# Start-up order of both attention passes: the first score and bias add, and the split of the output weight

A Trainium2 kernel in raw Bass, reviewed for correctness before it was run.

## The reference

~~~python
import numpy as np
import jax
import jax.numpy as jnp
def _softmax(x, axis=-1):
    return jax.nn.softmax(x, axis=axis)
def _gelu(x):
    return jax.nn.gelu(x, approximate=True)
def _silu(x):
    return jax.nn.silu(x)
def _sigmoid(x):
    return jax.nn.sigmoid(x)
def _layernorm(x, axis=-1, eps=1e-05):
    m = jnp.mean(x, axis=axis, keepdims=True)
    v = jnp.var(x, axis=axis, keepdims=True)
    return (x - m) / jnp.sqrt(v + eps)
def _scatter_add(tgt, idx, src, axis=0):
    return tgt.at[idx].add(src)
def _segment_sum(src, seg, n):
    return jax.ops.segment_sum(src, seg, n)
kernel_name = 'mk_adj_resnorm_d2_adj_r2_d04b25'
def setup_inputs(seed: int=0):
    np.random.seed(seed)
    _w = jnp.asarray
    def _rec_inputs():
        import jax
        import jax.numpy as jnp
        _gk = jax.random.key(seed)
        x = -0.0001538 + 1 * jax.random.normal(jax.random.fold_in(_gk, 1), (64, 128, 384), jnp.float32)
        _a = jax.random.bernoulli(jax.random.fold_in(_gk, 2), 0.125, (64, 128, 128))
        _a = jnp.logical_or(_a, jnp.swapaxes(_a, -1, -2))
        _a = jnp.logical_or(_a, jnp.eye(128, dtype=bool))
        _af = _a.astype(jnp.float32)
        _af = _af * jax.random.uniform(jax.random.fold_in(_gk, 3), (64, 128, 128), jnp.float32, 0.05, 4.42607)
        adj = _af
        return (x, adj)
    x, adj = _rec_inputs()
    def _L0_gnn_setup():
        import jax, jax.numpy as jnp
        import numpy as np
        NUM_HEADS = 12
        HIDDEN = 384
        HEAD = HIDDEN // NUM_HEADS
        SCALE = HIDDEN ** (-0.5)
        key = jax.random.key(seed)
        ks = jax.random.split(key, 8)
        B, N = (16, 256)
        std = HIDDEN ** (-0.5)
        return {'x': jax.random.normal(ks[0], (B, N, HIDDEN), dtype=jnp.float32), 'encoding_bias': jax.random.normal(ks[1], (B, N, N), dtype=jnp.float32), 'Wq': jax.random.normal(ks[2], (HIDDEN, HIDDEN), dtype=jnp.float32) * std, 'Wk': jax.random.normal(ks[3], (HIDDEN, HIDDEN), dtype=jnp.float32) * std, 'Wv': jax.random.normal(ks[4], (HIDDEN, HIDDEN), dtype=jnp.float32) * std, 'bv': jax.random.normal(ks[5], (HIDDEN,), dtype=jnp.float32) * 0.01, 'Wo': jax.random.normal(ks[6], (HIDDEN, HIDDEN), dtype=jnp.float32) * std, 'bo': jax.random.normal(ks[7], (HIDDEN,), dtype=jnp.float32) * 0.01}
    _L0_gnn_all = _L0_gnn_setup()
    _L0_gnn_in = {k: v for k, v in _L0_gnn_all.items() if k in ('Wq', 'Wk', 'Wv', 'bv', 'Wo', 'bo')}
    del _L0_gnn_all
    def _L1_gnn_setup():
        import jax, jax.numpy as jnp
        import numpy as np
        D_MODEL = 384
        NHEADS = 8
        D_FF = 1536
        B, N = (8, 512)
        EPS = 1e-06
        def _rmsnorm(x, alpha, gamma):
            x = x * jax.lax.rsqrt(jnp.mean(x * x, axis=-1, keepdims=True) + EPS)
            return alpha * x + gamma
        key = jax.random.key(seed)
        ks = jax.random.split(key, 10)
        d, f = (D_MODEL, D_FF)
        s = 1.0 / np.sqrt(d)
        inp = {'x': jax.random.normal(ks[0], (B, N, d), dtype=jnp.float32), 'attn_bias': jax.random.normal(ks[1], (B, N, N), dtype=jnp.float32), 'wq': jax.random.normal(ks[2], (d, d), dtype=jnp.float32) * s, 'bq': jnp.zeros((d,), jnp.float32), 'wk': jax.random.normal(ks[3], (d, d), dtype=jnp.float32) * s, 'bk': jnp.zeros((d,), jnp.float32), 'wv': jax.random.normal(ks[4], (d, d), dtype=jnp.float32) * s, 'bv': jnp.zeros((d,), jnp.float32), 'wo': jax.random.normal(ks[5], (d, d), dtype=jnp.float32) * s, 'bo': jnp.zeros((d,), jnp.float32), 'w1': jax.random.normal(ks[6], (d, f), dtype=jnp.float32) * s, 'b1': jnp.zeros((f,), jnp.float32), 'w2': jax.random.normal(ks[7], (f, d), dtype=jnp.float32) * (1.0 / np.sqrt(f)), 'b2': jnp.zeros((d,), jnp.float32), 'alpha1': jnp.ones((d,), jnp.float32), 'gamma1': jnp.ones((d,), jnp.float32), 'alpha2': jnp.ones((d,), jnp.float32), 'gamma2': jnp.ones((d,), jnp.float32)}
        return inp
    _L1_gnn_all = _L1_gnn_setup()
    _L1_gnn_in = {k: v for k, v in _L1_gnn_all.items() if k in ('wq', 'bq', 'wk', 'bk', 'wv', 'bv', 'wo', 'bo', 'w1', 'b1', 'w2', 'b2', 'alpha1', 'gamma1', 'alpha2', 'gamma2')}
    del _L1_gnn_all
    return {'x': x, 'adj': adj, 'L0_gnn_Wq': _L0_gnn_in['Wq'], 'L0_gnn_Wk': _L0_gnn_in['Wk'], 'L0_gnn_Wv': _L0_gnn_in['Wv'], 'L0_gnn_bv': _L0_gnn_in['bv'], 'L0_gnn_Wo': _L0_gnn_in['Wo'], 'L0_gnn_bo': _L0_gnn_in['bo'], 'L1_gnn_wq': _L1_gnn_in['wq'], 'L1_gnn_bq': _L1_gnn_in['bq'], 'L1_gnn_wk': _L1_gnn_in['wk'], 'L1_gnn_bk': _L1_gnn_in['bk'], 'L1_gnn_wv': _L1_gnn_in['wv'], 'L1_gnn_bv': _L1_gnn_in['bv'], 'L1_gnn_wo': _L1_gnn_in['wo'], 'L1_gnn_bo': _L1_gnn_in['bo'], 'L1_gnn_w1': _L1_gnn_in['w1'], 'L1_gnn_b1': _L1_gnn_in['b1'], 'L1_gnn_w2': _L1_gnn_in['w2'], 'L1_gnn_b2': _L1_gnn_in['b2'], 'L1_gnn_alpha1': _L1_gnn_in['alpha1'], 'L1_gnn_gamma1': _L1_gnn_in['gamma1'], 'L1_gnn_alpha2': _L1_gnn_in['alpha2'], 'L1_gnn_gamma2': _L1_gnn_in['gamma2']}
def reference(x, adj, L0_gnn_Wq, L0_gnn_Wk, L0_gnn_Wv, L0_gnn_bv, L0_gnn_Wo, L0_gnn_bo, L1_gnn_wq, L1_gnn_bq, L1_gnn_wk, L1_gnn_bk, L1_gnn_wv, L1_gnn_bv, L1_gnn_wo, L1_gnn_bo, L1_gnn_w1, L1_gnn_b1, L1_gnn_w2, L1_gnn_b2, L1_gnn_alpha1, L1_gnn_gamma1, L1_gnn_alpha2, L1_gnn_gamma2):
    import jax
    import jax.numpy as jnp
    def _L0_gnn_ref(x, encoding_bias, Wq, Wk, Wv, bv, Wo, bo):
        import jax, jax.numpy as jnp
        import numpy as np
        NUM_HEADS = 12
        HIDDEN = 384
        HEAD = HIDDEN // NUM_HEADS
        SCALE = HIDDEN ** (-0.5)
        B, N, _ = x.shape
        q = (x @ Wq.T).reshape(B, N, NUM_HEADS, HEAD)
        k = (x @ Wk.T).reshape(B, N, NUM_HEADS, HEAD)
        v = (x @ Wv.T + bv).reshape(B, N, NUM_HEADS, HEAD)
        a = jnp.einsum('bnhd,bmhd->bhnm', q, k) * SCALE + encoding_bias[:, None, :, :]
        pad_mask = jnp.all(a == 0, axis=-1)
        a = jnp.where(pad_mask[..., None], -jnp.inf, a)
        a = jax.nn.softmax(a, axis=-1)
        a = jnp.nan_to_num(a)
        o = jnp.einsum('bhnm,bmhd->bnhd', a, v).reshape(B, N, HIDDEN)
        return o @ Wo.T + bo
    def _L1_gnn_ref(x, attn_bias, wq, bq, wk, bk, wv, bv, wo, bo, w1, b1, w2, b2, alpha1, gamma1, alpha2, gamma2):
        import jax, jax.numpy as jnp
        import numpy as np
        D_MODEL = 384
        NHEADS = 8
        D_FF = 1536
        B, N = (8, 512)
        EPS = 1e-06
        def _rmsnorm(x, alpha, gamma):
            x = x * jax.lax.rsqrt(jnp.mean(x * x, axis=-1, keepdims=True) + EPS)
            return alpha * x + gamma
        b, n, d = x.shape
        h = NHEADS
        dh = d // h
        scaling = dh ** (-0.5)
        def split_heads(t):
            return t.reshape(b, n, h, dh).transpose(0, 2, 1, 3)
        q = split_heads(x @ wq + bq)
        k = split_heads(x @ wk + bk)
        v = split_heads(x @ wv + bv)
        scores = jnp.einsum('bhqd,bhkd->bhqk', q, k) * scaling
        scores = scores + attn_bias[:, None, :, :]
        attn = jax.nn.softmax(scores, axis=-1)
        ctx = jnp.einsum('bhij,bhjd->bhid', attn, v)
        ctx = ctx.transpose(0, 2, 1, 3).reshape(b, n, d)
        attn_out = ctx @ wo + bo
        x = _rmsnorm(x + attn_out, alpha1, gamma1)
        ff = jax.nn.silu(x @ w1 + b1) @ w2 + b2
        x = _rmsnorm(x + ff, alpha2, gamma2)
        return x
    x = _layernorm(x + _L0_gnn_ref(x, adj, L0_gnn_Wq, L0_gnn_Wk, L0_gnn_Wv, L0_gnn_bv, L0_gnn_Wo, L0_gnn_bo), axis=-1)
    x = _layernorm(x + _L1_gnn_ref(x, adj, L1_gnn_wq, L1_gnn_bq, L1_gnn_wk, L1_gnn_bk, L1_gnn_wv, L1_gnn_bv, L1_gnn_wo, L1_gnn_bo, L1_gnn_w1, L1_gnn_b1, L1_gnn_w2, L1_gnn_b2, L1_gnn_alpha1, L1_gnn_gamma1, L1_gnn_alpha2, L1_gnn_gamma2), axis=-1)
    return x
_drawn_inputs = setup_inputs
def setup_inputs(seed=0):
    import zlib
    import numpy as np
    out = dict(_drawn_inputs(seed))
    spreads = {'L1_gnn_bq': (0.0, 0.8),
     'L1_gnn_bk': (0.0, 0.8),
     'L1_gnn_bv': (0.0, 0.1),
     'L1_gnn_bo': (0.0, 0.1),
     'L1_gnn_b1': (0.0, 0.329),
     'L1_gnn_b2': (0.0, 0.1),
     'L1_gnn_alpha1': (1.0, 0.2),
     'L1_gnn_gamma1': (1.0, 0.2),
     'L1_gnn_alpha2': (1.0, 0.2),
     'L1_gnn_gamma2': (1.0, 0.2)}
    factors = {'L0_gnn_bv': 5.101, 'L0_gnn_bo': 5.889}
    for name, (base, spread) in spreads.items():
        noise = np.random.default_rng([zlib.crc32(name.encode()), seed]).standard_normal(out[name].shape)
        drawn = base * np.exp(spread * noise) if base else spread * noise
        out[name] = jnp.asarray(drawn.astype(out[name].dtype))
    for name, factor in factors.items():
        out[name] = (out[name] * factor).astype(out[name].dtype)
    return out
~~~

## The kernel before

This version passed the check below.

Parts that the change does not touch are left out, as marked.

~~~python
from contextlib import ExitStack
import concourse.bass as bass
from concourse import mybir
F32 = mybir.dt.float32
F32R = mybir.dt.float32r
ALU = mybir.AluOpType
ACT = mybir.ActivationFunctionType
AX = mybir.AxisListType
P = 128
D = 384
DC = D // P
G = 4
TOK = G * P
HIGH, LOW = 0, 1
PARTS = [(HIGH, HIGH), (HIGH, LOW), (LOW, HIGH)]
LOWEST = -3.4028234663852886e38
LN_EPS = 1e-5
RMS_EPS = 1e-6
def at_least(eng, sem, value):
    if isinstance(value, int) and value <= 0:
        return
    eng.wait_ge(sem, value)
def at_least_apart(eng, sem, value, passed):
    if isinstance(value, int):
        at_least(eng, sem, value)
    else:
# ... lines 27 to 36 left out
def attention_pass(nc, tag, x_in, xT_in, adj_in, wq_in, wk_in, wv_in, wo_in, bq_in, bk_in, bv_in, bo_in,
                   alpha_in, gamma_in, out, heads, masked,
                   x_nat, x_loaded, x_ahead, ahead, stored, stored_before):
    B = x_in.shape[0]
    TILES = B // G
    DH = D // heads
    SCALE = float(D if masked else DH) ** -0.5
    HB = 4
    NB = heads // HB
    DHP = 32 if DH == 32 else 64
    OC = heads * DHP // P
    HPC = P // DHP
# ... lines 49 to 54 left out
    NBLK = len(blocks)
# ... lines 56 to 62 left out
    rms = alpha_in is not None
    given = xT_in is not None
    XS = 0 if given else DC
    USE = {"X": 0, "K": XS, "Q": XS + DC, "V": XS + 2 * DC}
    USES = XS + 2 * DC + G
    HIGHS = XS + 2 * DC
    XP = 2 if given else 1
    with ExitStack() as ctx:
        def sb(name, shape, dt=F32):
            return ctx.enter_context(nc.sbuf_tensor(f"{tag}_{name}", shape, dt))
        def sem(name):
            return ctx.enter_context(nc.semaphore(f"{tag}_{name}"))
# ... lines 75 to 88 left out
        xT = sb("xT", [P, XP, 2, DC, TOK], F32R)
        if given:
            xT_raw = sb("xT_raw", [P, 2, TOK])
        qT = sb("qT", [P, 2, 2, DC, TOK], F32R)
# ... lines 93 to 101 left out
        row_max = sb("row_max", [P, 2, heads])
        neg_max = sb("neg_max", [P, 2, heads])
        row_abs = sb("row_abs", [P, 2, heads])
        row_sum = sb("row_sum", [P, 2, heads])
        inv_sum = sb("inv_sum", [P, 2, heads])
        weight = sb("weight", [P, 2, heads])
        stats = sb("stats", [P, 6])
        mean_var = sb("mean_var", [P, 2, 2])
        scalars = sb("scalars", [P, 4])
        minus_half = sb("minus_half", [P, 1])
        bank = ctx.enter_context(nc.psum_tensor(f"{tag}_bank", [P, 8, 512], F32))
        s_bank = bank[:, 0:NB, :]
        JB = 7 - NB
        j_bank = bank[:, NB:7, :]
        o_bank = bank[:, 7, :]
        w_loaded = [sem(f"w_loaded{i}") for i in range(4)]
        vectors_loaded = sem("vectors_loaded")
        bias_scaled = sem("bias_scaled")
        blk_zeroed = sem("blk_zeroed")
        zeroed = sem("zeroed")
        const_made = sem("const_made")
        w_high = sem("w_high")
        w_low = sem("w_low")
        xT_staged = [sem(f"xT_staged{i}") for i in range(2)]
        xT_loaded = [sem(f"xT_loaded{i}") for i in range(2)]
        xT_high = sem("xT_high")
        xT_low = sem("xT_low")
        adj_loaded = [sem(f"adj_loaded{i}") for i in range(2)]
        k_blk_loaded = [sem(f"k_blk_loaded{i}") for i in range(2)]
        j_ready = sem("j_ready")
        s_ready = sem("s_ready")
        t_ready = sem("t_ready")
        pv_ready = sem("pv_ready")
        op_ready = sem("op_ready")
        high_done = sem("high_done")
        exp_done = sem("exp_done")
        pT_ready = sem("pT_ready")
        o_high_done = sem("o_high_done")
        j_done = sem("j_done")
        s_read = sem("s_read")
        neg_max_ready = sem("neg_max_ready")
        abs_done = sem("abs_done")
        inv_ready = sem("inv_ready")
        weight_ready = sem("weight_ready")
        o_low_done = sem("o_low_done")
        y_ready = sem("y_ready")
        stats_ready = sem("stats_ready")
        mean_var_ready = sem("mean_var_ready")
        xb_ready = sem("xb_ready")
        probs_ready = sem("probs_ready")
        pool_step = sem("pool_step")
        fin_ready = sem("fin_ready")
        dve_passed, pool_passed, sp_passed = sem("dve_passed"), sem("pool_passed"), sem("sp_passed")
        x_v = x_in.rearrange("(t g) p d -> t p g d", g=G)
        adj_v = adj_in.rearrange("(t g) p k -> t p g k", g=G)
        out_v = out.rearrange("(t g) p d -> t g p d", g=G)
        if given:
            xT_v = xT_in.rearrange("(c p) (t n) -> t p c n", p=P, n=TOK)
        second = scores[:, :, :].rearrange("p h k -> p (h k)") if given else x_nat[:, 1, :, :].rearrange("p g d -> p (g d)")
        stage = [probs[:, :, :, :].rearrange("p a h k -> p (a h k)")[:, 0:DC * D].rearrange("p (c d) -> p c d", c=DC),
                 second[:, 0:DC * D].rearrange("p (c d) -> p c d", c=DC),
                 v[:, :, :, :, :].rearrange("p a g h d -> p (a g h d)")[:, 0:DC * D].rearrange("p (c d) -> p c d", c=DC),
                 pT[:, :, :].rearrange("p h k -> p (h k)")[:, 0:OC * D].rearrange("p (c d) -> p c d", c=OC)]
        FIRST = [("X", c) for c in range(XS)] + [(k, c) for k in "KQ" for c in range(DC)] + [("V", g) for g in range(G)]
        if given:
            EARLY = [[], [], [], []]
            BEFORE = [[("K", 0)], [("K", 2)], [("Q", 1), ("Q", 2)], [("V", 1)]]
            AFTER = [[("K", 1)], [("Q", 0)], [("V", 0)], [("V", 2), ("V", 3)]]
            EXPS = [{"start": 10, "pT": 12}] * G
        else:
            EARLY = [[("X", 0), ("X", 1), ("X", 2)], [], [], []]
            BEFORE = [[], [("K", 2), ("Q", 0)], [("Q", 2), ("V", 0)], [("V", 2)]]
            AFTER = [[("K", 0), ("K", 1)], [("Q", 1)], [("V", 1)], [("V", 3)]]
            EXPS = [{("X", 1): 4, "pT": 8, ("K", 0): 12}, {"start": 5, ("K", 2): 9, "pT": 12},
                    {"start": 5, ("Q", 2): 8, "pT": 12}, {"start": 4, "pT": 12}]
        is_last = lambda t: isinstance(t, int) and t == TILES - 1
        block = ctx.enter_context(nc.Block())
        weights = [(stage[0], wk_in, w_qkv[1], 1.0), (stage[1], wq_in, w_qkv[0], SCALE),
                   (stage[2], wv_in, w_qkv[2], 1.0), (stage[3], wo_in, w_o, 1.0)]
        W_READY = {"K": 1, "Q": 2, "V": 3, "O": 4}
        vectors = [(bv_b, bv_in), (bo_b, bo_in)] + ([(alpha_b, alpha_in), (gamma_b, gamma_in)] if rms else [])
        columns = [(bq_c, bq_in), (bk_c, bk_in)] if biased else []
        n_vectors = len(vectors) + len(columns)
        n_wo = 1 if DHP == DH else heads
        @block.sync
        def _(sp):
            def load_w(i):
                st, w, _, _ = weights[i]
                sp.dma_start(st, w.rearrange("(c p) n -> p c n", p=P)).then_inc(w_loaded[i], 16)
            def load_x(t, p):
                sp.dma_start(x_nat[:, p, :, :], x_v[bass.ds(t, 1)].rearrange("a p g d -> p (a g) d")).then_inc(x_loaded[p], 16)
            def stage_xT(t):
                sp.dma_start(x_nat[:, t, :, :].rearrange("p g d -> p (g d)"),
                             xT_v[t]).then_inc(xT_staged[t], 16)
            def load_xT(t, p, c):
                at_least_apart(sp, xT_low, (t + 2) * DC + c - 1, sp_passed)
                if c == 0:
                    at_least_apart(sp, j_ready, (t + 1) * USES, sp_passed)
                sp.dma_start(xT_raw[:, (p * DC + c) % 2, :], xT_v[bass.ds(t + 2, 1), :, c].rearrange("a p n -> p (a n)")).then_inc(xT_loaded[(p * DC + c) % 2], 16)
            def load_adj(t, p):
                sp.dma_start(adj[:, p, :, :], adj_v[bass.ds(t, 1)].rearrange("a p g d -> p (a g) d")).then_inc(adj_loaded[p], 16)
            def load_k_blk(t, p, g):
                n = t * G + g
                at_least_apart(sp, high_done, t * HIGHS + USE["Q"], sp_passed)
                at_least_apart(sp, j_done, t * USES + USE["Q"], sp_passed)
                at_least_apart(sp, s_ready, (n - 1) * NB, sp_passed)
                if DH == 32:
                    for j in range(HB):
                        r = j * DH
                        sp.dma_start(
                            k_blk[r:r + DH, g % 2, :, :, :].rearrange("p s (c j) k -> p (s c) j k", j=HB)[:, :, j, :].bitcast(F32),
                            kT[r:r + DH, p, :, :, g * P:(g + 1) * P].rearrange("p s c k -> p (s c) k").bitcast(F32),
                        ).then_inc(k_blk_loaded[g % 2], 16)
                else:
                    for i, (c, _, r, rows) in enumerate(blocks):
                        sp.dma_start(k_blk[r:r + rows, g % 2, :, i, :].bitcast(F32),
                                     kT[r:r + rows, p, :, c, g * P:(g + 1) * P].bitcast(F32)).then_inc(k_blk_loaded[g % 2], 16)
            def store(t, g):
                n = t * G + g
                at_least_apart(sp, fin_ready, n + 1, sp_passed)
                sp.dma_start(out_v[bass.ds(t, 1), g].rearrange("a p d -> p (a d)"), o_nat[:, g % 2, :]).then_inc(stored[g % 2], 16)
            load_w(0)
            if given:
                stage_xT(0)
            elif not x_ahead:
                load_x(0, 0)
            load_w(1)
            for dst, src in columns:
                with nc.allow_non_contiguous_dma(reason="bias columns, 384 elements once"):
# ... lines 231 to 234 left out
            load_adj(0, 0)
            if given:
                stage_xT(1)
            if DHP == DH:
# ... lines 239 to 247 left out
            load_k_blk(0, 0, 1)
            if given:
                for i in range(2):
                    sp.wait_ge(xT_low, (i + 1) * DC)
# ... lines 252 to 258 left out
            def tile(t, pair, p):
                for g in range(G):
                    if not (is_last(t) and g >= 2):
                        load_k_blk(t + (g + 2) // G, (p + (g + 2) // G) % 2, (g + 2) % G)
                    if is_last(t) and g == 2:
# ... lines 264 to 266 left out
                        for dst, src, loaded in ahead:
                            sp.dma_start(dst, src).then_inc(loaded, 16)
                    more = not (isinstance(t, int) and t >= TILES - 2)
                    if g < DC and more and given:
                        load_xT(t, p, g)
                    if g == 3 and more:
# ... lines 273 to 277 left out
                    if g >= 2:
                        store(t, g - 2)
                    elif not (isinstance(t, int) and t == 0):
                        store(t - 1, g + 2)
            walk_tiles(sp, TILES, tile)
# ... lines 283 to 285 left out
        def _(pe):
# ... lines 287 to 289 left out
            def have_xT(t):
                if given:
                    at_least(pe, xT_low, (t + 1) * DC)
                else:
# ... lines 294 to 308 left out
                    for k, (c, a, b) in enumerate(todo):
                        mm = pe.matmul(dst, w[:, a, c, i * P:(i + 1) * P], xT[:, p % XP, b, c, :],
                                       start=k == 0, stop=k == len(todo) - 1)
                else:
                    have_xT(t)
                    free_j(t, k_use)
                    todo = [(c, a, b) for c in range(DC) for a, b in PARTS]
                    for k, (c, a, b) in enumerate(todo):
                        mm = pe.matmul(dst[:, 0:D], xT[:, p % XP, a, c, i * P:(i + 1) * P], w_qkv[2][:, b, c, :],
                                       start=k == 0, stop=k == len(todo) - 1)
                mm.then_inc(j_ready, 1)
            def score(t, p, g):
                n = t * G + g
                at_least(pe, k_blk_loaded[g % 2], 16 * (HB if DH == 32 else NBLK) * (t * 2 + g // 2 + 1))
                at_least(pe, j_done, t * USES + USE["V"])
                for b in range(NB):
                    mine = [r for r in runs if r[3] // HB == b]
                    if isinstance(n, int) and n == 1:
                        pe.wait_ge(s_read, b + 1)
                    at_least(pe, pT_ready, (n - 2) * NB + b + 1)
                    for k, (c, i, m, h) in enumerate(mine):
                        for a, part in enumerate(PARTS):
                            col = (h % HB) * P
                            mm = pe.matmul(s_bank[:, b, col:col + m * P], qT[:, p, part[0], c, g * P:(g + 1) * P],
                                           k_blk[:, g % 2, part[1], i:i + m, :],
                                           start=k == 0 and a == 0, stop=k == len(mine) - 1 and a == 2,
                                           skip_group_check=len(mine) > 1)
                    mm.then_inc(s_ready, 1)
            def turn(t, g):
                n = t * G + g
                for q in range(NB):
                    at_least(pe, probs_ready, n * NB + q + 1)
                    at_least(pe, s_read, (min(n + 2, B) if isinstance(n, int) else n + 2) * NB)
                    for j in range(HB):
                        mm = pe.transpose(s_bank[:, q, j * P:(j + 1) * P],
                                          probs[:, g % 2, q * HB + j, :], ident[:, :])
                    mm.then_inc(t_ready, 1)
            def attend(t, p, g):
                n = t * G + g
                at_least(pe, j_done, t * USES + USE["V"] + g + 1)
                at_least(pe, y_ready, n)
                for h in range(heads):
                    if h % HB == 0:
                        at_least(pe, pT_ready, n * NB + h // HB + 1)
                    r = (h % HPC) * DHP
                    c = h // HPC
                    mm = pe.matmul(o_bank[r:r + DHP, c * P:(c + 1) * P], v[:, p, g, h, :], pT[:, h, :],
                                   start=True, stop=True)
                mm.then_inc(pv_ready, 1)
            def output(t, g):
                n = t * G + g
                if isinstance(t, int) and t == 0 and g == 0:
                    pe.wait_ge(w_low, W_READY["O"])
                at_least(pe, o_low_done, n + 1)
                todo = [(c, a, b) for c in range(OC) for a, b in PARTS]
                for k, (c, a, b) in enumerate(todo):
                    mm = pe.matmul(o_bank[:, 0:D], oT[:, a, c, :], w_o[:, b, c, :],
                                   start=k == 0, stop=k == len(todo) - 1)
                mm.then_inc(op_ready, 1)
            pe.wait_ge(const_made, 2)
            for kind, i in FIRST:
                if kind != "X" and i == 0:
                    pe.wait_ge(w_low, W_READY[kind])
                project(0, 0, 0, kind, i)
                if (kind, i) == ("V", 0):
                    score(0, 0, 0)
            def tile(t, pair, p):
                for g in range(G):
                    last = is_last(t)
                    if g < G - 1:
                        score(t, p, g + 1)
                    elif not last:
                        score(t + 1, 1 - p, 0)
                    if not last:
                        for kind, i in EARLY[g]:
                            project(t + 1, pair + p, 1 - p, kind, i)
                    if g > 0:
                        output(t, g - 1)
                    elif not (isinstance(t, int) and t == 0):
                        output(t - 1, G - 1)
                    if not last:
                        for kind, i in BEFORE[g]:
                            project(t + 1, pair + p, 1 - p, kind, i)
                    turn(t, g)
                    if not last:
                        for kind, i in AFTER[g]:
                            project(t + 1, pair + p, 1 - p, kind, i)
                    attend(t, p, g)
            walk_tiles(pe, TILES, tile)
            output(TILES - 1, G - 1)
        @block.scalar
        def _(act):
            def high_w(i):
                st, _, dst, scale = weights[i]
                act.wait_ge(w_loaded[i], 16 * (n_wo if i == 3 else 1))
                act.activation(dst[:, HIGH, :, :], st, ACT.Copy, scale=scale).then_inc(w_high, 1)
            def high(t, p, kind, i):
                at_least(act, j_ready, t * USES + USE[kind] + i + 1)
                src = j_bank[:, (USE[kind] + i) % JB, :]
                if kind == "X":
                    op = act.activation(xT[:, 0, HIGH, i, :], src, ACT.Copy)
                else:
                    dst = (qT if kind == "Q" else kT)[:, p, HIGH, i, :]
                    if biased:
                        op = act.activation(dst, src, ACT.Identity, bias=(bqs_c if kind == "Q" else bk_c)[:, i:i + 1])
                    else:
                        op = act.activation(dst, src, ACT.Copy)
                op.then_inc(high_done, 1)
            def exp(t, g, h):
                n = t * G + g
                if h % HB == 0:
                    at_least(act, neg_max_ready, n * NB + h // HB + 1)
                if h == 0:
                    at_least(act, t_ready, (n - 1) * NB)
                op = act.activation(probs[:, g % 2, h, :], scores[:, h, :], ACT.Exp,
                                    bias=neg_max[:, g % 2, h:h + 1], accum_out=row_sum[:, g % 2, h:h + 1])
                if h % HB == HB - 1:
                    op.then_inc(exp_done, 1)
            def copy_pT(t, g, q):
                n = t * G + g
                at_least(act, t_ready, n * NB + q + 1)
                act.activation(pT[:, q * HB:(q + 1) * HB, :].rearrange("p h k -> p (h k)"),
                               s_bank[:, q, :], ACT.Copy).then_inc(pT_ready, 1)
            def high_o(t, g):
                at_least(act, pv_ready, t * G + g + 1)
                act.activation(oT[:, HIGH, :, :].rearrange("p c k -> p (c k)"), o_bank[:, 0:OC * P],
                               ACT.Copy).then_inc(o_high_done, 1)
            def high_xT(pair, p, c):
                k = p * DC + c
                at_least(act, xT_loaded[k % 2], 16 * (pair * DC + k // 2 + 1))
                act.activation(xT[:, p, HIGH, c, :], xT_raw[:, k % 2, :], ACT.Copy).then_inc(xT_high, 1)
            def high_staged(i, c):
                act.wait_ge(xT_staged[i], 16)
                act.activation(xT[:, i, HIGH, c, :], x_nat[:, i, :, :].rearrange("p g d -> p (g d)")[:, c * TOK:(c + 1) * TOK],
                               ACT.Copy).then_inc(xT_high, 1)
            if given:
                high_w(0)
            for c in range(DC):
                if given:
                    high_staged(0, c)
                else:
                    high(0, 0, "X", c)
            if not given:
                high_w(0)
            high_w(1)
# ... lines 454 to 463 left out
            for c in range(DC):
                if given:
                    high_staged(1, c)
            for h in range(heads):
                exp(0, 0, h)
            def tile(t, pair, p):
                for g in range(G):
# ... lines 471 to 480 left out
                    def highs(uses):
                        for kind, i in uses:
                            if kind != "V" and not last:
                                high(t + 1, 1 - p, kind, i)
                            exps((kind, i))
                    if given and g > 0 and not (isinstance(t, int) and t >= TILES - 2):
                        high_xT(pair, p, g - 1)
                    exps("start")
# ... lines 489 to 496 left out
        def _(dve):
            dve.memset(minus_half[:, :], -0.5).then_inc(zeroed, 1)
            if DHP != DH:
                dve.memset(stage[3], 0.0).then_inc(zeroed, 1)
            def low_w(i):
                st, _, dst, scale = weights[i]
                dve.wait_ge(w_high, i + 1)
# ... lines 504 to 535 left out
                        at_least_apart(dve, s_ready, n * NB + h // HB + 1, dve_passed)
                    op = dve.tensor_tensor_reduce(out=scores[:, h, :], in0=s_bank[:, h // HB, (h % HB) * P:(h % HB + 1) * P],
                                                  in1=adj[:, p, g, :], scale=1.0, scalar=LOWEST, op0=ALU.add,
                                                  op1=ALU.max, accum_out=row_max[:, g % 2, h:h + 1])
                    if h % HB == HB - 1:
                        op.then_inc(s_read, 1)
                    if h % HB == HB - 1:
                        q = h // HB
                        at_least(dve, s_read, n * NB + q + 1)
                        dve.tensor_scalar(neg_max[:, g % 2, q * HB:(q + 1) * HB], row_max[:, g % 2, q * HB:(q + 1) * HB],
                                          -1.0, None, ALU.mult).then_inc(neg_max_ready, 1)
            def largest(t, g):
                dve.tensor_reduce(row_abs[:, g % 2, :], scores[:, :, :], AX.X, ALU.max,
                                  apply_absolute_value=True).then_inc(abs_done, 1)
            def weigh(t, g):
                n = t * G + g
                at_least(dve, exp_done, (n + 1) * NB)
                dst = inv_sum if masked else weight
                dve.reciprocal(dst[:, g % 2, :], row_sum[:, g % 2, :]).then_inc(inv_ready if masked else weight_ready, 1)
                if masked:
                    at_least(dve, inv_ready, n + 1)
                    at_least(dve, abs_done, n + 1)
                    dve.scalar_tensor_tensor(out=weight[:, g % 2, :], in0=row_abs[:, g % 2, :], scalar=0.0,
                                             in1=inv_sum[:, g % 2, :], op0=ALU.is_gt,
                                             op1=ALU.mult).then_inc(weight_ready, 1)
            def residual(t, p, g):
                n = t * G + g
                at_least(dve, op_ready, n + 1)
                at_least(dve, xb_ready, n + 1)
                at_least(dve, fin_ready, n - 1)
                dve.tensor_tensor(y[:, g % 2, :], o_bank[:, 0:D], xb[:, g % 2, :], ALU.add).then_inc(y_ready, 1)
            def moments(t, g):
                n = t * G + g
                at_least(dve, y_ready, n + 1)
                dve.bn_stats(stats[:, :], y[:, g % 2, :]).then_inc(stats_ready, 1)
                at_least_apart(dve, stats_ready, n + 1, dve_passed)
                dve.bn_aggr(mean_var[:, g % 2, :], stats[:, :]).then_inc(mean_var_ready, 1)
            def low_o(t, g):
                at_least(dve, o_high_done, t * G + g + 1)
                dve.tensor_tensor(oT[:, LOW, :, :].rearrange("p c k -> p (c k)"), o_bank[:, 0:OC * P],
                                  oT[:, HIGH, :, :].rearrange("p c k -> p (c k)").bitcast(F32),
                                  ALU.subtract).then_inc(o_low_done, 1)
            def low_staged(i, c):
                dve.wait_ge(xT_high, i * DC + c + 1)
                dve.tensor_tensor(xT[:, i, LOW, c, :], x_nat[:, i, :, :].rearrange("p g d -> p (g d)")[:, c * TOK:(c + 1) * TOK],
                                  xT[:, i, HIGH, c, :].bitcast(F32), ALU.subtract).then_inc(xT_low, 1)
            if given:
                low_w(0)
                for c in range(DC):
                    low_staged(0, c)
            for kind, i in FIRST:
                if (kind, i) == ("K", 0):
                    if not given:
                        low_w(0)
                    low_w(1)
                    dve.wait_ge(vectors_loaded, 16 * n_vectors)
                    if biased:
                        dve.wait_ge(bias_scaled, 1)
                if (kind, i) == ("K", 1):
                    low_w(2)
                    if DHP != DH:
                        dve.wait_ge(w_low, 3)
                        dve.memset(v[:, :, :, :, DH:DHP].rearrange("p a g h d -> p (a g h) d"), 0.0).then_inc(zeroed, 1)
                evacuate(0, 0, kind, i)
                if (kind, i) == ("V", 0):
                    add_adjacency(0, 0, 0, 0)
                if (kind, i) == ("V", 1) and given:
                    for c in range(DC):
                        low_staged(1, c)
            if masked:
                largest(0, 0)
            weigh(0, 0)
            low_w(3)
            def tile(t, pair, p):
                for g in range(G):
                    last = is_last(t)
                    final = last and g == G - 1
                    nt, npair, np_, ng = (t, pair, p, g + 1) if g < G - 1 else (t + 1, pair + p, 1 - p, 0)
                    if not final:
                        add_adjacency(nt, npair, np_, ng)
                    if not last:
                        for kind, i in EARLY[g]:
                            evacuate(t + 1, 1 - p, kind, i)
                    if g > 0:
                        residual(t, p, g - 1)
                        moments(t, g - 1)
                    elif not (isinstance(t, int) and t == 0):
                        residual(t - 1, 1 - p, G - 1)
                    if not last:
                        for kind, i in BEFORE[g]:
                            evacuate(t + 1, 1 - p, kind, i)
                    if g == 0 and not (isinstance(t, int) and t == 0):
                        moments(t - 1, G - 1)
                    if masked and not final:
                        largest(nt, ng)
                    if not final and given:
                        weigh(nt, ng)
                    if not last:
                        for kind, i in AFTER[g]:
                            evacuate(t + 1, 1 - p, kind, i)
                    if not final and not given:
                        weigh(nt, ng)
                    low_o(t, g)
            walk_tiles(dve, TILES, tile)
            residual(TILES - 1, 1, G - 1)
            moments(TILES - 1, G - 1)
        @block.gpsimd
        def _(pool):
            pool.memset(ident[:, :], 0.0).then_inc(const_made, 1)
            pool.wait_ge(const_made, 1)
            pool.affine_select(out=ident[:, :], in_=ident[:, :], compare_op=ALU.not_equal, fill=1.0,
                               base=0, pattern=[[-1, P]], channel_multiplier=1).then_inc(const_made, 1)
            for i in range(2):
                pool.memset(k_blk[:, i, :, :, :].rearrange("p s b k -> p (s b k)").bitcast(F32), 0.0).then_inc(blk_zeroed, 1)
            pool.wait_ge(zeroed, 1)
            pool.wait_ge(vectors_loaded, 16 * n_vectors)
            STEPS = 5 if rms else 3
            def add_bo(t, pair, p, g):
                n = t * G + g
                if g == 0:
                    at_least(pool, x_loaded[p], 16 * (pair + 1))
                at_least(pool, y_ready, n - 1)
                pool.tensor_tensor(xb[:, g % 2, :], x_nat[:, p, g, :], bo_b[:, :], ALU.add).then_inc(xb_ready, 1)
            def normalise(t, g):
                n = t * G + g
                at_least(pool, weight_ready, n + 1)
                for q in range(NB):
                    hs = slice(q * HB, (q + 1) * HB)
                    pool.tensor_tensor(probs[:, g % 2, hs, :], probs[:, g % 2, hs, :],
                                       weight[:, g % 2, hs].unsqueeze(2).to_broadcast([P, HB, P]),
                                       ALU.mult).then_inc(probs_ready, 1)
            def finish(t, g):
                n = t * G + g
                at_least(pool, mean_var_ready, n + 1)
                at_least_apart(pool, stored[g % 2], 16 * (t * 2 + g // 2), pool_passed)
                mean, var = mean_var[:, g % 2, 0:1], mean_var[:, g % 2, 1:2]
                done = n * STEPS
                if rms:
                    pool.tensor_tensor(scalars[:, 0:1], mean, mean, ALU.mult).then_inc(pool_step, 1)
                    at_least_apart(pool, pool_step, done + 1, pool_passed)
                    pool.tensor_scalar(scalars[:, 1:2], scalars[:, 0:1], var, RMS_EPS, ALU.add, ALU.add).then_inc(pool_step, 1)
                    done = done + 1
                else:
                    pool.tensor_scalar(scalars[:, 1:2], var, LN_EPS, None, ALU.add).then_inc(pool_step, 1)
                pool.wait_ge(pool_step, done + 1)
# ... lines 681 to 700 left out
            def tile(t, pair, p):
                for g in range(G):
                    if given and g > 0 and not (isinstance(t, int) and t >= TILES - 2):
                        low_xT(t, p, g - 1)
                    if g > 0:
                        finish(t, g - 1)
                    elif not (isinstance(t, int) and t == 0):
                        finish(t - 1, G - 1)
                    if g < G - 1:
# ... lines 710 to 716 left out
def feed_forward_pass(nc, x_in, h_in, w1_in, b1_in, w2_in, b2_in, alpha_in, gamma_in, out,
                      x_nat, h_nat, h_loaded, first_piece, first_loaded, stored_before):
    TILES = x_in.shape[0] // G
    FF = w1_in.shape[1]
    FC = FF // P
    LAG = 2
    TURN = 6
    RING = 3
    with ExitStack() as ctx:
        def sb(name, shape, dt=F32):
            return ctx.enter_context(nc.sbuf_tensor(f"ff_{name}", shape, dt))
        def sem(name):
            return ctx.enter_context(nc.semaphore(f"ff_{name}"))
# ... lines 730 to 748 left out
        bank = ctx.enter_context(nc.psum_tensor("ff_bank", [P, 8, 512], F32))
# ... lines 750 to 784 left out
        block = ctx.enter_context(nc.Block())
        is_last = lambda t: isinstance(t, int) and t == TILES - 1
        PC = D // P
        PIECES = 2 * FC // PC
# ... lines 789 to 803 left out
        SPLIT = [-2, -1] + [PC * (i // 2 - 1) + i % 2 for i in range(2, PIECES)]
        vectors = [(b2_b, b2_in), (gamma_b, gamma_in), (alpha_b, alpha_in)]
        @block.sync
        def _(sp):
# ... lines 808 to 828 left out
            def tile(t, pair, p):
                if not is_last(t):
                    at_least_apart(sp, hT_psum, (t + 1) * DC, sp_passed)
                    at_least_apart(sp, sums_ready, 2 * (t + 1), sp_passed)
                    load(t + 1)
                if not (isinstance(t, int) and t == 0):
                    at_least_apart(sp, fin_ready, t * G, sp_passed)
                    sp.dma_start(out_v[bass.ds(t - 1, 1)].rearrange("a p g d -> p (a g) d"), o_nat[:, :, :]).then_inc(stored, 16)
# ... lines 837 to 842 left out
        def _(pe):
# ... lines 844 to 850 left out
            def first(t, p, m):
                if m == 0:
                    at_least(pe, hT_low, (t + 1) * DC)
                if isinstance(t, int) and t == 0 and m % PC == 0:
                    pe.wait_ge(w_low, 2 * (m // PC) + 1)
                at_least(pe, silu_done, t * FC + m - 1)
# ... lines 857 to 861 left out
            def second(t, m):
                at_least(pe, g_low, t * FC + m + 1)
                if isinstance(t, int) and t == 0 and m % PC == 0:
                    pe.wait_ge(w_low, 2 * (m // PC) + 2)
                for g in range(G):
# ... lines 867 to 880 left out
            def tile(t, pair, p):
                for m in range(FC):
                    first(t, p, m)
                    if m >= LAG:
                        second(t, m - LAG)
                    elif not (isinstance(t, int) and t == 0):
                        second(t - 1, FC + m - LAG)
                    if TURN <= m < TURN + DC and not is_last(t):
# ... lines 889 to 893 left out
        def _(act):
# ... lines 895 to 907 left out
            def tile(t, pair, p):
                for m in range(FC):
# ... lines 910 to 915 left out
                    act.activation(gT[:, m % RING, HIGH, :], act_out[:, m % 2, :], ACT.Copy).then_inc(g_high, 1)
                    if isinstance(t, int) and t == 0:
                        high_pieces(m)
                    if TURN <= m < TURN + DC and not is_last(t):
# ... lines 920 to 927 left out
        def _(dve):
# ... lines 929 to 974 left out
            def tile(t, pair, p):
                for m in range(FC):
                    n = t * FC + m
                    at_least(dve, g_high, n + 1)
                    dve.tensor_tensor(gT[:, m % RING, LOW, :], act_out[:, m % 2, :],
                                      gT[:, m % RING, HIGH, :].bitcast(F32), ALU.subtract).then_inc(g_low, 1)
                    if isinstance(t, int) and t == 0:
                        low_pieces(m)
                    if TURN <= m < TURN + DC and not is_last(t):
                        low_hT(t + 1, 1 - p, m - TURN)
                    if not (isinstance(t, int) and t == 0):
                        after(t - 1, 1 - p, m)
            walk_tiles(dve, TILES, tile)
# ... lines 988 to 990 left out
        def _(pool):
# ... lines 992 to 997 left out
            STEPS = 6
# ... lines 999 to 1034 left out
            def tile(t, pair, p):
                if not (isinstance(t, int) and t == 0):
                    norms(t - 1)
                    for g in range(G):
                        finish(t - 1, g)
                if isinstance(t, int) and t == 0:
                    pool.wait_ge(w_low, PIECES)
                if not is_last(t):
# ... lines 1043 to 1045 left out
def build(nc, x, xT, adj, q0, k0, v0, bv0, o0, bo0, q1, bq1, k1, bk1, v1, bv1, o1, bo1,
          w1, b1, w2, b2, alpha1, gamma1, alpha2, gamma2, out):
    x1 = nc.dram_tensor("x1", x.shape, F32, kind="Internal").ap()
    h1 = nc.dram_tensor("h1", x.shape, F32, kind="Internal").ap()
    with ExitStack() as ctx:
        def sb(name, shape):
            return ctx.enter_context(nc.sbuf_tensor(name, shape, F32))
        def sem(name):
            return ctx.enter_context(nc.semaphore(name))
# ... lines 1055 to 1071 left out
_INS = ['x', 'x_turned', 'adj', 'L0_gnn_Wq', 'L0_gnn_Wk', 'L0_gnn_Wv', 'L0_gnn_bv', 'L0_gnn_Wo', 'L0_gnn_bo',
# ... lines 1073 to 1075 left out
_TURNED = ['L0_gnn_Wq', 'L0_gnn_Wk', 'L0_gnn_Wv', 'L0_gnn_Wo']
def kernel(**inputs):
# ... lines 1078 to 1083 left out
    for name in _INS:
# ... lines 1085 to 1087 left out
        args.append(nc.dram_tensor(f"in_{name}_dram", a.shape, _mybir.dt.from_np(a.dtype), kind="ExternalInput").ap())
    args.append(nc.dram_tensor("out_dram", (64, 128, 384), _mybir.dt.float32, kind="ExternalOutput").ap())
# ... lines 1090 to 1093 left out
~~~

## The change

The change shortens the run-in before the steady tile loop. In the pass that turns its own input, the first score and the matching bias add move one V projection later on TensorE and VectorE. VectorE's low-half split of the output weight moves out of the preamble to just after the bias add of group 1. That lets the scores of group 1 be read and their exponentials start sooner, and the low half of `w_o` is still ready before the first output projection.

~~~diff
--- before.py
+++ after.py
@@ -162,8 +162,9 @@
                  second[:, 0:DC * D].rearrange("p (c d) -> p c d", c=DC),
                  v[:, :, :, :, :].rearrange("p a g h d -> p (a g h d)")[:, 0:DC * D].rearrange("p (c d) -> p c d", c=DC),
                  pT[:, :, :].rearrange("p h k -> p (h k)")[:, 0:OC * D].rearrange("p (c d) -> p c d", c=OC)]
         FIRST = [("X", c) for c in range(XS)] + [(k, c) for k in "KQ" for c in range(DC)] + [("V", g) for g in range(G)]
+        SCORE_BEHIND = ("V", 0 if given else 1)
         if given:
             EARLY = [[], [], [], []]
             BEFORE = [[("K", 0)], [("K", 2)], [("Q", 1), ("Q", 2)], [("V", 1)]]
             AFTER = [[("K", 1)], [("Q", 0)], [("V", 0)], [("V", 2), ("V", 3)]]
@@ -369,9 +370,9 @@
             for kind, i in FIRST:
                 if kind != "X" and i == 0:
                     pe.wait_ge(w_low, W_READY[kind])
                 project(0, 0, 0, kind, i)
-                if (kind, i) == ("V", 0):
+                if (kind, i) == SCORE_BEHIND:
                     score(0, 0, 0)
             def tile(t, pair, p):
                 for g in range(G):
                     last = is_last(t)
@@ -596,24 +597,25 @@
                     if DHP != DH:
                         dve.wait_ge(w_low, 3)
                         dve.memset(v[:, :, :, :, DH:DHP].rearrange("p a g h d -> p (a g h) d"), 0.0).then_inc(zeroed, 1)
                 evacuate(0, 0, kind, i)
-                if (kind, i) == ("V", 0):
+                if (kind, i) == SCORE_BEHIND:
                     add_adjacency(0, 0, 0, 0)
                 if (kind, i) == ("V", 1) and given:
                     for c in range(DC):
                         low_staged(1, c)
             if masked:
                 largest(0, 0)
             weigh(0, 0)
-            low_w(3)
             def tile(t, pair, p):
                 for g in range(G):
                     last = is_last(t)
                     final = last and g == G - 1
                     nt, npair, np_, ng = (t, pair, p, g + 1) if g < G - 1 else (t + 1, pair + p, 1 - p, 0)
                     if not final:
                         add_adjacency(nt, npair, np_, ng)
+                    if isinstance(t, int) and t == 0 and g == 0:
+                        low_w(3)
                     if not last:
                         for kind, i in EARLY[g]:
                             evacuate(t + 1, 1 - p, kind, i)
                     if g > 0:
~~~

## The check

The check is the build for the chip, then a run in the instruction-level simulator with its race detector on. The run must end, and the outputs must be finite and agree with the reference within bounds. The ways it can end:

A. it passes
B. a data race: two accesses to the same memory (SBUF, PSUM or DRAM) that nothing orders, a PSUM bank conflict among them
C. a semaphore race: a wait that different increments can meet, or an increment or clear that is not ordered with a wait and can change what the wait sees
D. deadlock or hang: instructions wait on each other for ever, whether the build finds the cycle, the simulator stops, or the run times out
E. NaN or inf turns up in an output or on the way
F. wrong values: finite, but they differ from the reference by more than the check allows
G. a read of memory that was never written or still holds another tile's data, or an access out of bounds
H. the build refuses the kernel: no space, an operand or instruction that the hardware rules do not allow, or a check of the builder such as low-precision accumulation
I. the chip stops the program with an error

## The review, before the run

**Moved score and bias add.** `SCORE_BEHIND` is `("V", 0)` when `xT_in` is given, so that pass keeps its order. In the other pass NB = 2, JB = 5 and USES = 13.
- PE projects V0 into j bank 4 and V1 into bank 0, whose latest earlier users are K1 and K2. DVE evacuates both before V0.
- `score(0,0,0)` waits for `j_done` ≥ 9, which X, K and Q supply. It also waits for `k_blk_loaded`, which needs nothing from V.
- DVE evacuates V0 and V1 before `add_adjacency`. PE has already issued both projections, so there is no cycle. Semaphore totals are unchanged.

**Moved `low_w(3)`: counts and liveness.**
- It still runs once, guarded by the integer `t == 0` and `g == 0`, so `w_low` ends at 4.
- `output(0,0)` waits for `W_READY["O"]` = 4 in PE's g = 1 step. DVE gets there without needing that output.
- It needs `w_high` ≥ 4. The old order required this even earlier, before the group-1 bias add that feeds ACT's next exponentials, so no deadlock is introduced.
- The low half of `w_o` is therefore written before PE reads it.

**Moved `low_w(3)`: its source buffer.** This is the place that deserves the least trust. `weights[3]` takes its source from `stage[3]`, which is a view of `pT`: `pT[:, :, :].rearrange("p h k -> p (h k)")[:, 0:OC * D]`. `low_w` unpacks that source to form the residual. ACT later overwrites the same bytes in `copy_pT(0, 0, q)`. In the first pass the staged weight covers elements 0 to 1151, and `copy_pT` with q = 0 writes elements 0 to 511.

What must order DVE's read before ACT's write:
- `copy_pT` waits only for `t_ready` ≥ n*NB + q + 1.
- `turn(0,0)` raises `t_ready` after `probs_ready` ≥ q + 1 and `s_read` ≥ 2*NB, which is 6 in the first pass.
- `probs_ready` comes from Pool after `weight_ready` ≥ 1, that is after `weigh(0,0)`. This precedes `low_w(3)` in both versions.
- `s_read` reaches 2*NB at the last reduce of `add_adjacency(0,0,0,1)`.

Before the change, `low_w(3)` stood ahead of that `add_adjacency` in DVE order. The `s_read` wait in `turn` therefore also proved that the staged weight had been read. Now `low_w(3)` stands behind it, so all six increments can arrive while DVE has yet to read `stage[3]`.

Other possible paths:
- PE's `project(1, "K", 0)` before the turn waits on `xT_low` and on freed j banks, both supplied by DVE's preamble. DVE evacuates this K0 only after `low_w(3)`, but `turn` does not wait for that.
- ACT's exponentials of group 1 wait on `neg_max_ready`, raised inside `add_adjacency`, ahead of `low_w(3)`.
- ACT's `high` waits only on `j_ready`, raised by PE.
- The `w_low` ≥ 4 wait in `output(0,0)` comes after `turn` and `attend`, so it is too late.
- No visible line on ACT waits for `w_low`. Parts of ACT's tile body are omitted, so a wait there cannot be excluded, but the old order did not need one.

The second pass has the same hole: `turn(0,0)` needs `s_read` ≥ 4 and follows only the X projections of tile 1.

In time, ACT still has exponentials and a K evacuation to do before `copy_pT`, so the read may well finish first and the values come out right. That is luck of speed, and no semaphore enforces it. A race detector should report VectorE's read of `pT` against ScalarE's write.

**Other checks.**
- `high_w(3)` reads the stage on ACT itself, ahead of ACT's `exp(0, 0, h)` calls, which `copy_pT`'s `t_ready` wait covers through `exp_done`, `weight_ready` and `probs_ready`.
- `scores`, `row_max`, `neg_max` and `xT` keep their writers and waits.
- There are no new shapes, dtypes or PSUM banks, and the arithmetic is unchanged.

Chances: A 9%, B 84%, C 1%, D 2%, E 0.5%, F 2%, G 1%, H 0.3%, I 0.2%.

Forecast: B

## The result

The version failed with a data race.

~~~text
RaceCondition: Single-core race (core 0)
WRITE(a0_pT) without proper synchronization with prior op READ(a0_pT) which is DVE instruction #78, but this WRITE is only synchronized with DVE instructions through #77.
Prior Instruction I-3818 : DVE TensorScalarPtr wait:S[a0_w_high]>=4 out=[dt.float32r@a0_w_o_set+1152:[[2304, 128], [1, 1152]]] in=[dt.float32@a0_pT_set:[[1536, 128], [1, 1152]], 1, dt.float32@a0_w_o_set:[[2304, 128], [1, 1152]]] op0=AluOpType.mult reverse0=False op1=AluOpType.subtract reverse1=False apply_transpose=False is_tensor_scalar_addr=False is_scalar_tensor_tensor=True is_tensor_tensor_scan=False negate_second_output=False  update:S[a0_w_low]++1
Current Instruction I-2940 : ACT Activation wait:S[a0_t_ready]>=1 out=[dt.float32@a0_pT_set:[[1536, 128], [1, 512]]] in=[dt.float32@a0_bank_set:[[4096, 128], [1, 512]], 0, 1, 0] func=ActivationFunctionType.Copy  update:S[a0_pT_ready]++1
~~~

## The repair

A later version passed the same check. Against the failing version:

~~~diff
--- before.py
+++ after.py
@@ -421,18 +421,20 @@
                     at_least(act, neg_max_ready, n * NB + h // HB + 1)
                 if h == 0:
                     at_least(act, t_ready, (n - 1) * NB)
                 op = act.activation(probs[:, g % 2, h, :], scores[:, h, :], ACT.Exp,
                                     bias=neg_max[:, g % 2, h:h + 1], accum_out=row_sum[:, g % 2, h:h + 1])
                 if h % HB == HB - 1:
                     op.then_inc(exp_done, 1)
             def copy_pT(t, g, q):
                 n = t * G + g
+                if isinstance(t, int) and t == 0 and g == 0 and q == 0:
+                    act.wait_ge(w_low, W_READY["O"])
                 at_least(act, t_ready, n * NB + q + 1)
                 act.activation(pT[:, q * HB:(q + 1) * HB, :].rearrange("p h k -> p (h k)"),
                                s_bank[:, q, :], ACT.Copy).then_inc(pT_ready, 1)
             def high_o(t, g):
                 at_least(act, pv_ready, t * G + g + 1)
                 act.activation(oT[:, HIGH, :, :].rearrange("p c k -> p (c k)"), o_bank[:, 0:OC * P],
                                ACT.Copy).then_inc(o_high_done, 1)
             def high_xT(pair, p, c):
                 k = p * DC + c
~~~

## Why

**The two accesses.** The tool names a VectorE read and a ScalarE write of `a0_pT`.

- The read waits for `S[a0_w_high]>=4`, updates `a0_w_low`, and writes `a0_w_o_set+1152`, the low half of the output weight. This is `low_w(3)`: `low_w(i)` waits for `w_high` ≥ `i + 1`. It reads 1152 elements per partition, which is `OC * D` = 3 × 384 with 12 heads, so this is the 12-head pass.
- The write waits for `S[a0_t_ready]>=1`. In `copy_pT` the wait is `n * NB + q + 1`, so n = 0 and q = 0: this is `copy_pT(0, 0, 0)`. It writes elements 0 to 511.

The two meet because the staged `wo` lives in `pT`: `pT[:, :, :].rearrange("p h k -> p (h k)")[:, 0:OC * D]`.

**Why nothing orders them.** `copy_pT` waits only for `t_ready`. PE raises that in `turn(0, 0)`, after `probs_ready` and after `at_least(pe, s_read, (min(n + 2, B) if isinstance(n, int) else n + 2) * NB)`, which is 2 × 3 = 6. The sixth `s_read` comes from the last reduce of `add_adjacency(0, 0, 0, 1)`. `probs_ready` goes back to `weigh(0, 0)`.

Before the change, `low_w(3)` stood after `weigh(0, 0)` and ahead of that `add_adjacency`. A wait meant for the scores therefore also proved that the staged weight had been read. The change put `low_w(3)` directly behind `add_adjacency`, so every increment that ScalarE's path depends on can arrive while the read is still pending.

The message agrees: the write is ordered "through #77" and the read is "#78". Just ahead of `low_w(3)` in code order stands the last `neg_max_ready` increment of `add_adjacency(0, 0, 0, 1)`. That increment would be covered if ScalarE runs exponentials of group 1 before the copy, as `{"start": 10, "pT": 12}` suggests. ScalarE's tile body and the VectorE instruction count are not fully printed, so #77 is not tied to that line for certain.

**The repair.** These lines remove the race:

`if isinstance(t, int) and t == 0 and g == 0 and q == 0:`
`act.wait_ge(w_low, W_READY["O"])`

`W_READY["O"]` is 4. Each `low_w` adds one to `w_low`, and `low_w(3)` is the fourth in VectorE's order. ScalarE now cannot write `pT` until VectorE's read has completed.

One wait is enough. Later `copy_pT` calls follow it in ScalarE's stream, and `low_w(3)` reads `stage[3]` once; the other printed reader, `high_w(3)`, is covered through `low_w(3)`'s own wait for `w_high` ≥ 4. This is a real cure, since it names the producer of the event that matters. It adds no cycle: `low_w(3)` needs `w_high` ≥ 4 and its place in VectorE's order, neither of which depends on `copy_pT(0, 0, 0)`. The passing run agrees.

The repair keeps the new place of `low_w(3)` and all of `SCORE_BEHIND`. The `SCORE_BEHIND` lines have no part in the fault: with `xT_in` given they leave the order as it was, and the passing version still contains them.

**Not settled.** The tool stopped at the 12-head pass. The second pass shares `attention_pass` and, from the printed lines, the same gap, but no run shows it racing. Nor is it shown whether the bytes were in fact overwritten early in the simulated run, or what the new wait costs in time.

## On a chip

It could do harm on a chip: if ScalarE won, VectorE would subtract the high half from transposed probabilities in elements 0 to 511, and the low half of `w_o`, made once, would be wrong for every tile of the pass. This rests on the code and on the Trainium skill's page "Trainium Architecture — The Big Picture", which says that engines run in parallel, ordered only by semaphores, and that unsynchronised access to the same memory is a real hazard. Whether ScalarE would win in practice is not shown.

## The review in hindsight

The review was right, in letter and in cause. The deciding step was to ask what buffer the moved instruction reads: "`weights[3]` takes its source from `stage[3]`, which is a view of `pT`". It then followed ScalarE's overwrite back through `t_ready`, `probs_ready` and `s_read`, and put a number on the last link: six increments, the sixth from `add_adjacency(0,0,0,1)`. Comparing the place of `low_w(3)` with that line in both versions showed that the old order had protected the read by position only.

It also predicted the pair the tool reported, VectorE's read of `pT` against ScalarE's write, with the extents 1152 and 512 elements. It checked the tempting `w_low` wait in `output(0,0)` and saw that it comes after `turn` and `attend`. It left room for a wait in ScalarE's omitted lines; the run shows that none covered the read.

Its statement that "The second pass has the same hole" follows from the printed lines but remains unconfirmed by a run.

## What to carry to other kernels

When an instruction moves later on its engine, list the buffers it reads as well as those it writes, and find who overwrites each one next. A semaphore raised by a neighbouring instruction may have protected the read only because the read stood ahead of it in program order; moving the read past that increment removes the protection while every count stays the same. Staging data in a buffer that has a later use deserves a check at the first overwrite on each overwriting engine: for the last reader on every engine, find what proves it complete there, such as a wait on a semaphore which that reader raises, or, for a compute reader, a compute instruction behind it on its engine (not a bare nop or `sem_inc`), directly or through a chain of waits on other engines.
